# A change to a kernel

A Trainium2 kernel in raw Bass. Each change is traced through the code before it is run; then its result is given, and at the end why.

## The inputs

From the reference program:

~~~python
kernel_name = 'mk_adj_ffn_d1_adj_r2_6eced2'
~~~

The reference program's inputs, by name, type and shape:

~~~text
x: float32 [2048, 512]
adj: float32 [2048, 2048]
L0_ffn_shared_w1: float32 [1024, 512]
L0_ffn_shared_w2: float32 [512, 1024]
L0_ffn_expert_w1: float32 [8, 1024, 512]
L0_ffn_expert_w2: float32 [8, 512, 1024]
L0_ffn_router_w: float32 [8, 512]
L0_ffn_ln_gamma: float32 [512]
L0_ffn_ln_beta: float32 [512]
~~~

## The kernel

This version passes the check below. Parts that the changes do not touch are left out, as marked.

~~~python
from contextlib import ExitStack
import concourse.bass as bass
from concourse import mybir
ALU = mybir.AluOpType
ACT = mybir.ActivationFunctionType
F32 = mybir.dt.float32
F16 = mybir.dt.float16
BF16 = mybir.dt.bfloat16
I32 = mybir.dt.int32
I16 = mybir.dt.int16
AX_X = mybir.AxisListType.X
ds = bass.ds
P = 128
N = 2048
D = 512
F = 1024
E = 8
UNITS = E + 1
NT = N // P
DB = D // P
FB = F // P
EPS = 1e-5
QMIN = 1e-5
Z_GROUPS = [(0, 8, (0, 1, 2, 3, 4, 5, 6, 7)), (8, 4, (0, 1, 2, 3)), (12, 4, (0, 1, 4, 5))]
Y_GROUPS = [(0, 6), (6, 6), (12, 4)]
G0_COLS = Z_GROUPS[0][1] * P
REST = N - G0_COLS
UNROLL = 4
A_SCALE = 256.0
U_SCALE = 16.0
CHUNK = 1024
CHUNKS = UNITS * F * D // (P * CHUNK)
ROUNDS = 4
ROUND_STEPS = 2 * NT // ROUNDS
EARLY = 6
EARLY_W1 = 2
EARLY0 = CHUNKS - ROUNDS * EARLY
MACROS = 12
STEPS = len(Y_GROUPS) * NT // MACROS
IDLE = 8
MIXED = 4
ROUTED_TILES = N // P + E - 1
TILES = NT + ROUTED_TILES
BASE_W = D + 1
RING = 6
AHEAD = RING - 1
PAD = N
ROUTE_TILE = 12
def build(nc, x, adj, adj_t, w1, w2, router_t, gamma, beta, out):
    with ExitStack() as ctx:
        def sb(name, shape, dt):
            return ctx.enter_context(nc.sbuf_tensor(name, shape, dt))
        def sem(name):
            return ctx.enter_context(nc.semaphore(name))
        x1_dram = nc.dram_tensor("x1_scratch", [N, D], F32, kind="Internal").ap()
        h_dram = nc.dram_tensor("h_scratch", [N + P, 2 * D], F16, kind="Internal").ap()
        base_dram = nc.dram_tensor("base_scratch", [N + P, BASE_W], F32, kind="Internal").ap()
        s2_dram = nc.dram_tensor("s2_scratch", [UNITS, D], F32, kind="Internal").ap()
# ... lines 59 to 62 left out
        HALF = REST // 2
# ... lines 64 to 66 left out
        a_in = region[:, o:o + 4 * 2 * N].bitcast(F32).rearrange("p (b n) -> p b n", b=4); o += 8 * N
        t_in = region[:, o:o + 2 * 2 * N].bitcast(F32).rearrange("p (b n) -> p b n", b=2)
# ... lines 69 to 71 left out
        xhat = zreg[:, :].bitcast(F32).rearrange("p (t d) -> p t d", t=NT)
# ... lines 73 to 79 left out
        HL = Y_GROUPS[0][1] * P
# ... lines 81 to 93 left out
        SLOTS = 4
# ... lines 95 to 98 left out
        part = [work[:, 0:2 * HALF], work[:, 2 * HALF:4 * HALF], hb[:, 0, :], hb[:, 1, :]]
        part = [v.rearrange("p (h n) -> p h n", h=2) for v in part]
# ... lines 101 to 107 left out
        mv4 = sb("mv4", [P, UNROLL, 2], F32)
        r4 = sb("r4", [P, 4, UNROLL], F32)
# ... lines 110 to 113 left out
        power = sb("power", [P, UNROLL], F32)
# ... lines 115 to 126 left out
        def late(shape, dt=F32):
            n = 1
            for v in shape:
                n *= v
            words = n if dt != F16 else n // 2
            v = zf[:, taken[0]:taken[0] + words]
            taken[0] += words
            v = v.bitcast(dt) if dt != F32 else v
            return v.rearrange("p (a b) -> p a b", a=shape[0]) if len(shape) == 2 else v
# ... lines 136 to 163 left out
        before = sb("before", [P, E, E], F32)
        unit = sb("unit", [1, TILES], I32)
        bank = [ctx.enter_context(nc.psum_tensor(f"bank{i}", [P, 512], F32)) for i in range(8)]
# ... lines 167 to 175 left out
        x_in = [sem("x_in0"), sem("x_in1")]
        small_in = sem("small_in")
        a_loaded = [sem(f"a_loaded{i}") for i in range(4)]
        t_loaded = [sem(f"t_loaded{i}") for i in range(2)]
# ... lines 180 to 182 left out
        xh_seq = sem("xh_seq")
        xab_ok = sem("xab_ok")
        nm_ok = sem("nm_ok")
        xv_ok = sem("xv_ok")
        xr_ok = sem("xr_ok")
        xc_ok = sem("xc_ok")
        xn_ok = sem("xn_ok")
        sum_ok = sem("sum_ok")
        rest_ok = sem("rest_ok")
        shi_ok = sem("shi_ok")
        slo_ok = sem("slo_ok")
        deg_seq = sem("deg_seq")
        deg_ok = sem("deg_ok")
        deg_root = sem("deg_root")
        dinv_ok = sem("dinv_ok")
        uhi_ok = sem("uhi_ok")
# ... lines 199 to 270 left out
        adj_j = adj.rearrange("(j p) n -> j p n", p=P)
        adjt_j = adj_t.rearrange("(j p) n -> j p n", p=P)
        x_t = x.rearrange("(t p) d -> p t d", p=P)
# ... lines 274 to 276 left out
        XOPS = 2 * UNROLL
        LN_OPS = 3
        WOPS = 3
        EARLY_CHUNKS = ROUNDS * EARLY + 2 * EARLY_W1
        SHARED_CHUNKS = EARLY_CHUNKS + 4 * STEPS
        S2_FROM = (CHUNKS - 32, 0, 0)
        def slot_count(n, b):
            return (n - b) * 8
        def early_count(rnd):
            return EARLY if rnd < 2 else EARLY + EARLY_W1
        def early(rnd, s):
            if isinstance(rnd, int) and rnd < 2:
                return EARLY * rnd + s, 2, EARLY0 + EARLY * rnd + s
            q = 2 * EARLY + (EARLY + EARLY_W1) * (rnd - 2) + s
            return (q, 1, EARLY_W1 * (rnd - 2) + s) if s < EARLY_W1 else (q, 2, EARLY0 + EARLY * rnd + s - EARLY_W1)
        def early_at(q):
            rnd = 0
            while q >= early_count(rnd):
                q -= early_count(rnd)
                rnd += 1
            return early(rnd, q)
        def by_dma(q):
            return isinstance(q, int) and q < EARLY_CHUNKS and q % 2 == 1
        def turn_count(q):
            return q // 2 + 1 if isinstance(q, int) and q < EARLY_CHUNKS else q + 1 - EARLY_CHUNKS // 2
        def turn_bank(q, b):
            return q // 2 % 2 if isinstance(q, int) and q < EARLY_CHUNKS else b
        def later(g, m, s):
            q = EARLY_CHUNKS + STEPS * m + s
            if s == STEPS - 1:
                return q, 2, m
            if isinstance(m, int) and m == MIXED and s == STEPS - 2:
                return q, 2, EARLY0 - 1
            before = m <= MIXED if isinstance(m, int) else g == 0
            return q, 1, (2 * EARLY_W1 if before else 2 * EARLY_W1 - 1) + (STEPS - 1) * m + s
        block = ctx.enter_context(nc.Block())
        @block.sync
        def _(sp):
            def load_a(j, s, first):
                if not first:
                    sp.wait_ge(slo_ok, j - 3)
                sp.dma_start(a_in[:, s, :], adj_j[ds(j, 1), :, :].rearrange("a p n -> (a p) n")).then_inc(a_loaded[s], 16)
                if not (first and s < 2):
                    sp.wait_ge(rest_ok, j - 1)
                sp.dma_start(t_in[:, s % 2, :], adjt_j[ds(j, 1), :, :].rearrange("a p n -> (a p) n")
                             ).then_inc(t_loaded[s % 2], 16)
            load_a(0, 0, True)
            sp.dma_start(xhat[:, 0:UNROLL, :], x_t[:, 0:UNROLL, :]).then_inc(x_in[0], 16)
            def load_x(batch):
                sp.dma_start(xhat[:, ds(UNROLL * batch, UNROLL), :], x_t[:, ds(UNROLL * batch, UNROLL), :]
                             ).then_inc(x_in[1], 16)
            load_a(1, 1, True)
            load_x(1)
            for s in range(2, UNROLL):
                load_a(s, s, True)
            with sp.Fori(1, NT // UNROLL - 1) as i:
                for s in range(UNROLL):
                    load_a(UNROLL * i + s, s, False)
                    if s == 0:
                        load_x(i + 1)
            for s in range(UNROLL):
                load_a(NT - UNROLL + s, s, False)
            sp.dma_start(gb[:, 0, :], gamma.rearrange("(a d) -> a d", a=1).to_broadcast([P, D])).then_inc(small_in, 16)
            sp.dma_start(gb[:, 1, :], beta.rearrange("(a d) -> a d", a=1).to_broadcast([P, D])).then_inc(small_in, 16)
            sp.dma_start(rt[:, :, :], router_t.rearrange("(b p) e -> p b e", p=P)).then_inc(small_in, 16)
            def turn(q):
                q, kind, c = early_at(q)
                dst = (w1t if kind == 1 else w2t)[:, ds(c * CHUNK, CHUNK)]
                sp.wait_ge(tern_ok, q + 1)
                sp.dma_start(dst.bitcast(I16).rearrange("p (k r) -> p k r", r=P), steps16[:, q % 2, :], transpose=True
                             ).then_inc(turned, 16)
            def load_early(rnd, s):
                q, kind, c = early(rnd, s)
                if q >= 3:
                    sp.wait_ge(tern_ok, q - 2)
                    if by_dma(q - 3):
                        turn(q - 3)
                if kind == 1:
                    sp.dma_start(raw_early[q % 3].rearrange("p (a d) -> p a d", a=2),
                                 w1_c[c, :, :, :]).then_inc(early_loaded[q % 3], 16)
                else:
                    sp.dma_start(raw_early[q % 3], w2_c[c, :, :]).then_inc(early_loaded[q % 3], 16)
            def load_w(chunk, b):
                q, kind, c = chunk
                sp.wait_ge(tern_ok, q - 1)
                if kind == 1:
                    sp.dma_start(raw[:, b, :].rearrange("p (a d) -> p a d", a=2),
                                 w1_c[ds(c, 1), :, :, :].rearrange("c p b d -> (c p) b d")).then_inc(raw_loaded[b], 16)
                else:
                    sp.dma_start(raw[:, b, :], w2_c[ds(c, 1), :, :].rearrange("c p f -> (c p) f")
                                 ).then_inc(raw_loaded[b], 16)
# ... lines 368 to 370 left out
            def macro(g, m, first):
# ... lines 372 to 385 left out
                if g == 0:
                    if first:
                        sp.wait_ge(z_acc, 3)
                    sp.dma_start(xg_r[:, ds(3 * m, 3), :], x_t[:, ds(3 * m, 3), :]).then_inc(xg_in, 16)
            sp.wait_ge(z_acc, 1)
            def columns_of(n):
                return ht[n % RING].rearrange("p (k t) -> p k t", t=P)
            def load_shared(n):
                if n >= RING:
                    sp.wait_ge(m1_ok, n - RING + 1)
                    sp.wait_ge(r_ok, n - RING + 1)
                elif n >= 4:
                    sp.wait_ge(tr_ok, 2 * CHUNKS - EARLY_CHUNKS // 2)
                else:
                    sp.wait_ge(p2_step, 2 * NT + 2 * n + 2)
                sp.wait_ge(h_stored[n % 2], 16 * (n // 2) + 16)
                sp.dma_start(columns_of(n), h_dram[n * P:(n + 1) * P, :], transpose=True).then_inc(ht_in[n % RING], 16)
            def load_routed(n):
                sp.wait_ge(hrow_got[n % SLOTS], 16 * ((n - NT) // SLOTS) + 16)
                sp.wait_ge(m1_ok, n - RING + 1)
                sp.dma_start(columns_of(n), hslot[n % SLOTS], transpose=True).then_inc(ht_in[n % RING], 16)
# ... lines 407 to 434 left out
            def load_scale(n, b):
                u = sp.value_load(unit[0:1, ds(n, 1)], min_val=0, max_val=UNITS - 1)
                sp.wait_ge(y_ok, n - 1)
                sp.dma_start(s2bc[:, b, :], s2_dram[ds(u, 1), :].to_broadcast([P, D])).then_inc(s2_in[b], 16)
# ... lines 439 to 446 left out
        def _(pool):
            def pool_wait(s, value):
                pool.wait_ge(s, value)
                pool.sem_inc(pool_waits, 1)
            nc.gpsimd.memset(ident[:], 0.0).then_inc(const0, 1)
            nc.gpsimd.memset(ident2[:], 0.0).then_inc(const0, 1)
            nc.gpsimd.memset(ones[:], 1.0).then_inc(const0, 1)
            nc.gpsimd.memset(before[:, :, :], 1.0).then_inc(const0, 1)
            nc.gpsimd.memset(s2[:, :], 0.0).then_inc(const0, 1)
            pool.wait_ge(const0, 5)
            nc.gpsimd.affine_select(out=ident[:], in_=ident[:], compare_op=ALU.not_equal, fill=1.0, base=0,
                                    pattern=[[-1, P]], channel_multiplier=1).then_inc(consts, 1)
            nc.gpsimd.affine_select(out=ident2[:], in_=ident2[:], compare_op=ALU.not_equal, fill=2.0 * A_SCALE,
                                    base=0, pattern=[[-1, P]], channel_multiplier=1).then_inc(consts, 1)
            nc.gpsimd.affine_select(out=tri[:], in_=ones[:], compare_op=ALU.is_gt, fill=0.0, base=0,
                                    pattern=[[1, P]], channel_multiplier=-1).then_inc(consts, 1)
            nc.gpsimd.memset(unit[:, 0:NT], 0).then_inc(consts, 1)
            nc.gpsimd.memset(power[:, :], -0.5).then_inc(consts, 1)
            nc.gpsimd.affine_select(out=before[:, :, :], in_=before[:, :, :], compare_op=ALU.is_gt, fill=0.0, base=0,
                                    pattern=[[1, E], [-1, E]], channel_multiplier=0).then_inc(consts, 1)
            nc.gpsimd.iota(first_of[:, :], pattern=[[-1, E]], base=E, channel_multiplier=0,
                           allow_small_or_imprecise_dtypes=True).then_inc(consts, 1)
            pool.wait_ge(consts, 7)
            def x_root(batch):
                pool.wait_ge(xv_ok, batch + 1)
                nc.gpsimd.tensor_tensor(r4[:, 1, :], r4[:, 0, :], power[:, :], ALU.pow).then_inc(xr_ok, 1)
            def degree_root(j, b):
                pool.wait_ge(deg_ok, j + 1)
                nc.gpsimd.tensor_tensor(dv[:, b, 3:4], dv[:, b, 2:3], power[:, 0:1], ALU.pow).then_inc(deg_root, 1)
            degree_root(0, 0)
            x_root(0)
            with pool.Fori(0, NT // UNROLL - 1) as i:
                for s in range(UNROLL):
                    degree_root(UNROLL * i + s + 1, (s + 1) % 2)
                x_root(i + 1)
            for s in range(UNROLL - 1):
                degree_root(NT - UNROLL + s + 1, (s + 1) % 2)
            def norm_pair(t, alone=False):
                for r in range(2):
                    pool.wait_ge(ln_var, t + r + 1)
                    nc.gpsimd.tensor_tensor(rb[:, :, 1], rb[:, :, 0], power[:, 0:2], ALU.pow).then_inc(ln_root, 1)
                for b in range(2):
                    pool.wait_ge(ln_normed, t + b + 1)
                    nc.gpsimd.tensor_tensor(xb[:, b, :], xb[:, b, :], gb[:, 0, :], ALU.mult).then_inc(h_seq, 1)
                    pool.wait_ge(h_seq, t + b + 1)
                    nc.gpsimd.tensor_tensor(xb[:, b, :], xb[:, b, :], gb[:, 1, :], ALU.add).then_inc(h_ok, 1)
                for b in range(2):
                    if alone:
                        pool.wait_ge(h_ok, t + b + 1)
                        pool.wait_ge(h_stored[b], slot_count(t + b, b))
                        nc.gpsimd.tensor_copy(hb[:, b, 0:D], xb[:, b, :]).then_inc(hhi_ok, 1)
                    pool.wait_ge(hhi_ok, t + b + 1)
                    nc.gpsimd.tensor_tensor(hb[:, b, D:2 * D], xb[:, b, :], hb[:, b, 0:D],
                                            ALU.subtract).then_inc(hlo_ok, 1)
                for b in range(2):
                    pool_wait(hlo_ok, t + b + 1)
                    pool.dma_start(h_dram[ds((t + b) * P, P), :], hb[:, b, :]).then_inc(h_stored[b], 16)
            pool.wait_ge(small_in, 48)
            with pool.Fori(0, Y_GROUPS[2][0] // 2) as i:
                norm_pair(2 * i)
            norm_pair(12, True)
            norm_pair(14, True)
            pool.wait_ge(hlo_ok, NT)
            for b in range(2):
                pool.wait_ge(h_stored[b], 16 * NT // 2)
            nc.gpsimd.memset(zero_row, 0.0).then_inc(zero_ok, 1)
            pool.wait_ge(zero_ok, 1)
            pool.dma_start(h_dram[N:N + P, :], zero_row[:, 0:D].bitcast(F16)).then_inc(pads_stored, 16)
            pool.dma_start(base_dram[N:N + P, :], zero_row).then_inc(pads_stored, 16)
            nc.gpsimd.iota(tile_no, pattern=[[1, ROUTED_TILES]], base=0, channel_multiplier=0,
                           allow_small_or_imprecise_dtypes=True).then_inc(route_consts, 1)
            nc.gpsimd.iota(tok_pad, pattern=[[P, NT]], base=-PAD, channel_multiplier=1,
                           allow_small_or_imprecise_dtypes=True).then_inc(route_consts, 1)
            pool.wait_ge(tr_ok, 2 * CHUNKS - EARLY_CHUNKS // 2)
            nc.gpsimd.iota(lane_no, pattern=[[1, P], [0, NT]], base=0, channel_multiplier=0,
                           allow_small_or_imprecise_dtypes=True).then_inc(route_consts, 1)
            pool.wait_ge(pads_stored, 32)
            pool.wait_ge(lst_ok, 1)
            def tokens(n):
                return bass.IndirectOffsetOnAxis(ap=lst[:, n - NT:n - NT + 1], axis=0)
            def gather_h(n):
                if n >= NT + SLOTS:
                    pool_wait(ht_in[(n - SLOTS) % RING], 16 * ((n - SLOTS) // RING) + 16)
                pool.indirect_dma_start(out=hslot[n % SLOTS], out_offset=None, in_=h_dram,
                                        in_offset=tokens(n)).then_inc(hrow_got[n % SLOTS], 16)
            def gather_base(n):
                pool.indirect_dma_start(out=base_t[:, n % 2, :], out_offset=None, in_=base_dram,
                                        in_offset=tokens(n)).then_inc(base_got[n % 2], 16)
            def scatter(n):
                pool_wait(y_ok, n + 1)
                pool.indirect_dma_start(out=out, out_offset=tokens(n), in_=o_t[:, n % 2, :], in_offset=None,
                                        bounds_check=N - 1, oob_is_err=False).then_inc(out_stored[n % 2], 16)
            for n in range(NT, NT + SLOTS):
                gather_h(n)
            pool.wait_ge(gate_stored, 16)
            for b in range(2):
                pool_wait(y_stored[b], 16 * NT // 2)
# ... lines 544 to 552 left out
            for b in range(2):
                pool.wait_ge(out_stored[b], 16 * ((ROUTED_TILES + 1 - b) // 2))
        @block.scalar
        def _(act):
            def high_s(j, b, first):
                act.wait_ge(sum_ok, j + 1)
                if not first:
                    act.wait_ge(p1_step, j - 1)
                    act.wait_ge(slo_ok, j - 1)
                nc.scalar.activation(hl_z[:, b % 2, 0, :], a_in[:, b, 0:G0_COLS], ACT.Copy, scale=A_SCALE).then_inc(shi_ok, 1)
            def high_u(i, s):
                j = UNROLL * i + s
                xj = xhat[:, ds(j, 1), :].rearrange("p a d -> p (a d)")
                act.wait_ge(xc_ok, i + 1)
                nc.scalar.activation(xj, xj, ACT.Identity, bias=r4[:, 3, s:s + 1], scale=r4[:, 2, s:s + 1]).then_inc(xn_ok, 1)
                act.wait_ge(dinv_ok, j + 1)
                act.wait_ge(xn_ok, j + 1)
                nc.scalar.activation(u_hi[:, ds(j * D, D)], xj, ACT.Copy, scale=dinv[:, ds(j, 1)]).then_inc(uhi_ok, 1)
            def x_moment(batch, k):
                s = k % UNROLL
                n = 2 * UNROLL * (batch - 1) + k
                if k == 0:
                    act.wait_ge(x_in[1], 16 * batch)
                if not (isinstance(batch, int) and batch == 1 and k == 0):
                    act.wait_ge(xab_ok, n)
                xt = xhat[:, ds(UNROLL * batch + s, 1), :].rearrange("p a d -> p (a d)")
                if k < UNROLL:
                    nc.scalar.activation(junk[:, :], xt, ACT.Copy, accum_out=xsum[:, 0, s:s + 1]).then_inc(xab_ok, 1)
                else:
                    act.wait_ge(nm_ok, batch + 1)
                    nc.scalar.activation(junk[:, :], xt, ACT.Square, bias=mv4[:, s, 0:1],
                                         accum_out=xsum[:, 1, s:s + 1]).then_inc(xab_ok, 1)
            BEFORE = {3: (6, 7)}
            AFTER = {0: (0, 1, 2), 1: (3,), 2: (4, 5)}
            def stream_round(i, last):
                for s in range(UNROLL):
                    if not last:
                        for k in BEFORE.get(s, ()):
                            x_moment(i + 1, k)
                    high_s(UNROLL * i + s, s, isinstance(i, int) and i == 0 and s < 2)
                    high_u(i, s)
                    if not last:
                        for k in AFTER.get(s, ()):
                            x_moment(i + 1, k)
            for i in range(NT // UNROLL):
                stream_round(i, i == NT // UNROLL - 1)
            def part_high(k):
                if k < 2:
                    act.wait_ge(rest_ok, NT)
                    act.wait_ge(p1_step, NT - 1)
                elif k >= 4:
                    act.wait_ge(rest_step, k - 3)
                nc.scalar.activation(part[k % 4][:, 0, :], kept[:, k // NT, k % NT, :], ACT.Copy,
                                     scale=A_SCALE).then_inc(parthi_ok, 1)
            def z_high(g):
                t0, count, banks = Z_GROUPS[g]
                act.wait_ge(z_acc, g + 1)
                for k in range(count):
                    nc.scalar.activation(z_hi[:, t0 + k, :], acc[banks[k]], ACT.Copy,
                                         scale=dinvz[:, t0 + k:t0 + k + 1]).then_inc(zhi_ok, 1)
            def sums(chunk, b, src, first=False):
                q, kind, c = chunk
                if not first:
                    act.wait_ge(tern_ok, q - 1)
                for a in range(2):
                    if not (isinstance(q, int) and q == 0 and a == 0):
                        act.wait_ge(abs_ok, 2 * q + a)
                    nc.scalar.activation(junk[:, :], src[:, a * D:(a + 1) * D], ACT.Abs,
                                         accum_out=asum[:, b, a:a + 1]).then_inc(abs_ok, 1)
            def store_w(chunk, b):
                q, kind, c = chunk
                dst = (w1t if kind == 1 else w2t)[:, ds(c * CHUNK, CHUNK)]
                if by_dma(q):
                    act.wait_ge(turned, 16 * (q // 2) + 16)
                    nc.scalar.activation(dst, dst.bitcast(I16), ACT.Sign).then_inc(wt_ok, 1)
                    return
                act.wait_ge(tr_ok, turn_count(q))
                nc.scalar.activation(dst, pst16[turn_bank(q, b)], ACT.Sign).then_inc(wt_ok, 1)
# ... lines 631 to 634 left out
            LAG = 3
# ... lines 636 to 690 left out
            def h_high(t, b):
                act.wait_ge(h_ok, t + 1)
                if not (isinstance(t, int) and t < 2):
                    act.wait_ge(h_stored[b], slot_count(t, b))
                nc.scalar.activation(hb[:, b, 0:D], xb[:, b, :], ACT.Copy).then_inc(hhi_ok, 1)
            def store_x1(g, xg):
                t0, count = Y_GROUPS[g]
                for k in range(0, count, 2):
                    act.wait_ge(x1_ok, t0 + k + 2)
                    act.dma_start(x1_t[:, t0 + k:t0 + k + 2, :], xg[:, k:k + 2, :]).then_inc(x1_stored, 16)
            s2_rows = s2_dram.rearrange("u (c k r) -> k (u c) r", k=4, r=32)
            def store_s2(part, c0, c1, base):
                act.wait_ge(s2t_ok, part + 1)
                for k in range(4):
                    act.dma_start(s2_rows[k, c0:c1, :], s2t[32 * k + c0 - base:32 * k + c1 - base, :]
                                  ).then_inc(s2_stored[part], 16)
            store_w(early(ROUNDS - 1, early_count(ROUNDS - 1) - LAG), (EARLY_CHUNKS - LAG) % 2)
            act.wait_ge(rest_step, 2 * NT - 2)
# ... lines 709 to 731 left out
            def tile(n, b, lead):
                for half in range(2):
                    act.wait_ge(pre_ok, 2 * n + half + 1)
                    if lead >= 1:
                        act.wait_ge(h1lo_ok, 2 * n + half - 1)
                    cols = slice(half * 512, half * 512 + 512)
                    nc.scalar.activation(h1[:, cols], pre[:, cols], ACT.Silu).then_inc(h1_ok, 1)
                    if lead >= 2:
                        act.wait_ge(m2_ok, n - 1)
                    if lead == 1:
                        act.wait_ge(ln_seq, 5 * 12 + 6)
                        act.wait_ge(x1_stored, 16 * NT // 2)
                    act.wait_ge(h1_ok, 2 * n + half + 1)
                    nc.scalar.activation(h1hl[:, b, 0, cols], h1[:, cols], ACT.Copy, scale=U_SCALE).then_inc(h1hi_ok, 1)
            def shared_store(n, b):
                act.wait_ge(y_ok, n + 1)
                act.dma_start(base_dram[ds(n * P, P), 0:D], base_t[:, b, 0:D]).then_inc(y_stored[b], 16)
            def store_gate():
                act.wait_ge(gate_ok, 1)
                act.dma_start(base_dram[0:N, D:D + 1].rearrange("(t p) a -> p (t a)", p=P), gate,
                              allow_slow_non_contiguous=True).then_inc(gate_stored, 16)
            def next_base(n, b):
                act.wait_ge(y_stored[b], 8 * (n - b))
                act.dma_start(base_t[:, b, 0:D], x1_t[:, ds(n, 1), :].rearrange("p a d -> p (a d)")
                              ).then_inc(base_in[b], 16)
            def shared_tile(n, r):
                tile(n, r % 2, min(n, 2) if isinstance(n, int) else 2)
                if not (isinstance(n, int) and n < 2):
                    next_base(n, r % 2)
                if not (isinstance(n, int) and n == 0):
                    shared_store(n - 1, (r + 1) % 2)
# ... lines 763 to 782 left out
        def _(dve):
            def chained(ins, s, value):
                ins.then_inc(s, 1)
                dve.wait_ge(s, value)
            dve.wait_ge(consts, 7)
            def x_stats(batch, s):
                t = UNROLL * batch + s
                chained(nc.vector.bn_stats(st4[:, s, :], xhat[:, ds(t, 1), :].rearrange("p a d -> p (a d)")),
                        xh_seq, XOPS * batch + 2 * s + 1)
                dve.sem_inc(dve_waits, 1)
                nc.vector.bn_aggr(mv4[:, s, :], st4[:, s, :]).then_inc(xh_seq, 1)
            def x_first():
                dve.wait_ge(xh_seq, XOPS)
                nc.vector.tensor_scalar(r4[:, 0, :], mv4[:, :, 1], EPS, None, ALU.add).then_inc(xv_ok, 1)
                chained(nc.vector.tensor_scalar(mv4[:, :, 0], mv4[:, :, 0], -1.0, None, ALU.mult), nm_ok, 1)
            def x_mean(batch):
                dve.wait_ge(xab_ok, 2 * UNROLL * batch - UNROLL)
                nc.vector.tensor_scalar(mv4[:, :, 0], xsum[:, 0, :], -1.0 / D, None, ALU.mult).then_inc(nm_ok, 1)
            def x_var(batch):
                dve.wait_ge(xab_ok, 2 * UNROLL * batch)
                nc.vector.tensor_scalar(r4[:, 0, :], xsum[:, 1, :], 1.0 / D, EPS, ALU.mult, ALU.add).then_inc(xv_ok, 1)
            def x_scales(batch, first):
                dve.wait_ge(xr_ok, batch + 1)
                if not first:
                    dve.wait_ge(nm_ok, batch + 1)
                    dve.wait_ge(xn_ok, UNROLL * batch)
                nc.vector.tensor_scalar(r4[:, 2, :], r4[:, 1, :], U_SCALE, None, ALU.mult)
                nc.vector.scalar_tensor_tensor(out=r4[:, 3, :], in0=mv4[:, :, 0], scalar=U_SCALE, in1=r4[:, 1, :],
                                               op0=ALU.mult, op1=ALU.mult).then_inc(xc_ok, 1)
            def sums_of(j, s):
                b = s % 2
                dve.wait_ge(a_loaded[s], 4 * (j - s) + 16)
                dve.wait_ge(t_loaded[b], 8 * (j - b) + 16)
                nc.vector.scalar_tensor_tensor(out=a_in[:, s, 0:G0_COLS], in0=a_in[:, s, 0:G0_COLS], scalar=1.0,
                                               in1=t_in[:, b, 0:G0_COLS], op0=ALU.mult, op1=ALU.add,
                                               accum_out=rs[:, b, 0:1]).then_inc(sum_ok, 1)
                halves = lambda v: v.rearrange("p (g n) -> p g n", g=2)
                nc.vector.scalar_tensor_tensor(out=kept[:, :, ds(j, 1), :].rearrange("p g j n -> p g (j n)"),
                                               in0=halves(a_in[:, s, G0_COLS:N]), scalar=1.0,
                                               in1=halves(t_in[:, b, G0_COLS:N]), op0=ALU.mult, op1=ALU.add,
                                               accum_out=rs[:, b, 1:2]).then_inc(rest_ok, 1)
                deg, safe = dv[:, b, 1:2], dv[:, b, 2:3]
                dve.wait_ge(sum_ok, j + 1)
                dve.wait_ge(rest_ok, j + 1)
                chained(nc.vector.tensor_scalar(deg, rs[:, b, 0:1], rs[:, b, 1:2], 0.5, ALU.add, ALU.mult), deg_seq, j + 1)
                nc.vector.tensor_scalar(safe, deg, 1.0, 1e-30, ALU.add, ALU.max).then_inc(deg_ok, 1)
            def dinv_of(j, b):
                deg, root = dv[:, b, 1:2], dv[:, b, 3:4]
                dve.wait_ge(deg_root, j + 1)
                nc.vector.scalar_tensor_tensor(out=dinv[:, ds(j, 1)], in0=deg, scalar=-1.0, in1=root,
                                               op0=ALU.is_gt, op1=ALU.mult).then_inc(dinv_ok, 1)
            def lows(j, s):
                b = s % 2
                dve.wait_ge(shi_ok, j + 1)
                nc.vector.scalar_tensor_tensor(out=hl_z[:, b, 1, :], in0=a_in[:, s, 0:G0_COLS], scalar=A_SCALE,
                                               in1=hl_z[:, b, 0, :], op0=ALU.mult, op1=ALU.subtract).then_inc(slo_ok, 1)
                xj = xhat[:, ds(j, 1), :].rearrange("p a d -> p (a d)")
                dve.wait_ge(uhi_ok, j + 1)
                nc.vector.scalar_tensor_tensor(out=u_lo[:, ds(j * D, D)], in0=xj, scalar=dinv[:, ds(j, 1)],
                                               in1=u_hi[:, ds(j * D, D)], op0=ALU.mult,
                                               op1=ALU.subtract).then_inc(ulo_ok, 1)
            def stream_round(i, last):
                for s in range(UNROLL):
                    j = UNROLL * i + s
                    more = s < UNROLL - 1 or not last
                    first = isinstance(i, int) and i == 0 and s == 0
                    if first:
                        lows(j, s)
                    if more:
                        sums_of(j + 1, (s + 1) % UNROLL)
                    if not last and s == 2:
                        x_mean(i + 1)
                    if not last and s == 3:
                        x_var(i + 1)
                    if not first:
                        lows(j, s)
                    if more:
                        dinv_of(j + 1, (s + 1) % 2)
                if not last:
                    x_scales(i + 1, False)
            sums_of(0, 0)
            dve.wait_ge(x_in[0], 16)
            for s in range(UNROLL):
                x_stats(0, s)
            x_first()
            dinv_of(0, 0)
            x_scales(0, True)
            stream_round(0, False)
            with dve.Fori(1, NT // UNROLL - 1) as i:
                stream_round(i, False)
            stream_round(NT // UNROLL - 1, True)
            dve.wait_ge(dinv_ok, NT)
            nc.vector.tensor_scalar(dinvz[:, :], dinv[:, :], 0.5 / A_SCALE, None, ALU.mult).then_inc(dinvz_ok, 1)
            def part_low(k):
                dve.wait_ge(parthi_ok, k + 1)
                nc.vector.scalar_tensor_tensor(out=part[k % 4][:, 1, :], in0=kept[:, k // NT, k % NT, :],
                                               scalar=A_SCALE, in1=part[k % 4][:, 0, :], op0=ALU.mult,
                                               op1=ALU.subtract).then_inc(partlo_ok, 1)
            def z_low(g):
                t0, count, banks = Z_GROUPS[g]
                dve.wait_ge(z_acc, g + 1)
                for k in range(count):
                    dve.wait_ge(zhi_ok, t0 + k + 1)
                    nc.vector.scalar_tensor_tensor(out=z_lo[:, t0 + k, :], in0=acc[banks[k]],
                                                   scalar=dinvz[:, t0 + k:t0 + k + 1], in1=z_hi[:, t0 + k, :],
                                                   op0=ALU.mult, op1=ALU.subtract).then_inc(zlo_ok, 1)
            def ternary(chunk, b, src, first=False):
                q, kind, c = chunk
# ... lines 891 to 894 left out
                else:
                    k, width, scale, total = 1, F, s2[:, ds(c, 1)], thr[:, b, 1, 1:2]
                    nc.vector.tensor_scalar(total, asum[:, b, 0:1], asum[:, b, 1:2], None, ALU.add).then_inc(w_seq, 1)
                    n += 1
                    dve.wait_ge(w_seq, base + n)
                nc.vector.tensor_scalar(scale, total, 1.0 / width, QMIN, ALU.mult, ALU.max)
                nc.vector.tensor_scalar(thr[:, b, 0, 0:k], total, 1.0 / width, QMIN, ALU.mult, ALU.max).then_inc(w_seq, 1)
                n += 1
                dve.wait_ge(w_seq, base + n)
# ... lines 904 to 923 left out
            def early_round(rnd):
                for s in range(ROUND_STEPS):
                    k = ROUND_STEPS * rnd + s + 2
                    if k < 2 * NT:
                        part_low(k)
                    if s < early_count(rnd):
                        q = early(rnd, s)[0]
                        ternary(early(rnd, s), q % 2, raw_early[q % 3], q < 2)
# ... lines 932 to 938 left out
            early_round(3)
            def turn_s2(part, done):
                dve.wait_ge(tern_ok, done)
                if part:
                    dve.wait_ge(s2_stored[part - 1], 64)
                nc.vector.transpose(s2t[:, :], s2[:, S2_FROM[part]:S2_FROM[part] + 32]).then_inc(s2t_ok, 1)
            def norm_parts(part, t):
                if isinstance(t, int) and t >= 12:
                    x1 = [xg_z[:, t - 12 + b, :] for b in range(2)]
# ... lines 948 to 953 left out
                if part:
                    src = [xb[:, b, :] for b in range(2)]
                    dve.wait_ge(ln_root, t + part)
                    for b in range(2):
                        nc.vector.tensor_scalar(src[b], x1[b] if part == 1 else src[b], mvb[:, b, 0:1], rb[:, b, 1:2],
                                                ALU.subtract, ALU.mult).then_inc(ln_seq if part == 1 else ln_normed, 1)
                if part == 2:
                    return
# ... lines 962 to 970 left out
                dve.wait_ge(ln_seq, n + 4)
                nc.vector.tensor_scalar(rb[:, :, 0], mvb[:, :, 1], EPS, None, ALU.add).then_inc(ln_var, 1)
            def low(g, J, b):
                nc_ = Y_GROUPS[g][1] * P
                src, dst = at[:, b, 0:nc_], hl[:, b, :, 0:nc_]
                if g == 2:
                    src, dst = at_end[:, (J - 2 * NT) % 3, :], hl_end[:, (J - 2 * NT) % 3, :, :]
                dve.wait_ge(athi_ok, J + 1)
                nc.vector.scalar_tensor_tensor(out=dst[:, 1, :], in0=src, scalar=A_SCALE, in1=dst[:, 0, :],
                                               op0=ALU.mult, op1=ALU.subtract).then_inc(atlo_ok, 1)
            NORM_STEPS = {0: (), 1: (0, 1, 2), 2: (0, 2, 3)}
            def macro(g, m, norm_t=None, x1_from=None):
                for s in range(STEPS):
                    b = s % 2
                    if not (isinstance(m, int) and m == 0 and s < 2) and (s != 1 or x1_from is None):
                        low(g, STEPS * m + s, b)
                    if s == 0 and x1_from is not None:
                        x1_of_group(g - 1, x1_from)
                        low(g, STEPS * m + 1, 1)
                    if not (isinstance(m, int) and m == IDLE):
                        ternary(later(g, m - (g == 2), s), b, raw[:, b, :])
                    if norm_t is not None and s in NORM_STEPS[g]:
                        norm_parts(NORM_STEPS[g].index(s), norm_t)
            def x1_of_group(g, xg):
                t0, count = Y_GROUPS[g]
                x_rows = xg if g < 2 else raw[:, :, :].rearrange("p b (t d) -> p (b t) d", d=D)
                if g < 2:
                    dve.wait_ge(xg_in, 16 * Y_GROUPS[2][0] // 3)
                dve.wait_ge(p2_step, NT * (g + 1))
                for k in range(count):
                    if g == 2 and k % 2 == 0:
                        dve.wait_ge(xz_in[k // 2], 16)
                    nc.vector.scalar_tensor_tensor(out=xg[:, k, :], in0=acc[k], scalar=1.0 / (A_SCALE * U_SCALE),
                                                   in1=x_rows[:, k, :], op0=ALU.mult, op1=ALU.add).then_inc(x1_ok, 1)
            r_n = [0]
            def rstep(ins):
                r_n[0] += 1
                chained(ins, r_seq, r_n[0])
# ... lines 1009 to 1030 left out
            LO = 2
            def tile(n, b, shared, lead, u, between=()):
                for half in range(2):
                    dve.wait_ge(m1_ok, n + 1)
                    if lead >= 1:
                        dve.wait_ge(h1_ok, 2 * n + half - 1)
                    nc.vector.tensor_tensor(
                        pre[:, half * 512:(half + 1) * 512].rearrange("p (f t) -> p f t", f=4),
# ... lines 1039 to 1049 left out
            def route(n):
                row = lambda v: v[:, ds(n, 1), :].rearrange("p a e -> p (a e)")
                dve.wait_ge(r_ok, n + 1)
                chained(nc.vector.tensor_reduce(row(lg), ps_r[:, 0:3 * E].rearrange("p (a e) -> p e a", e=E),
                                                AX_X, ALU.add), l_seq, LO * n + 1)
                chained(nc.vector.tensor_reduce(mx[:, ds(n, 1)], row(lg), AX_X, ALU.max), l_seq, LO * n + 2)
                nc.vector.scalar_tensor_tensor(out=row(key), in0=row(lg), scalar=mx[:, ds(n, 1)], in1=first_of[:, :],
                                               op0=ALU.is_equal, op1=ALU.mult).then_inc(l_ok, 1)
# ... lines 1058 to 1076 left out
            def shared_tile(n, r, routes=(), between=()):
                lead = min(n, 2) if isinstance(n, int) else 2
                tile(n, r % 2, True, lead, 0, between)
                if not (isinstance(n, int) and n == 0):
                    output(n - 1, (r + 1) % 2, True, min(n - 1, 2) if isinstance(n, int) else 2)
                for t in routes:
                    route(t)
# ... lines 1084 to 1097 left out
            def rs_(ins):
                q[0] += 1
                chained(ins, rt_seq, q[0])
# ... lines 1101 to 1124 left out
            def mark_lanes():
                dve.wait_ge(route_consts, 3)
                nc.vector.tensor_tensor(lane_hot, lane_no, rr[:, 0:1, :].to_broadcast([P, P, NT]),
                                        ALU.is_equal).then_inc(slots_ok, 1)
# ... lines 1129 to 1142 left out
            def list_of_tokens():
                dve.wait_ge(list_ok, 1)
                nc.vector.tensor_scalar(lst, ps_list, float(PAD), None, ALU.add).then_inc(lst_ok, 1)
# ... lines 1146 to 1149 left out
            def load_unit(n):
                return dve.value_load(unit[0:1, ds(n, 1)], min_val=0, max_val=UNITS - 1)
# ... lines 1152 to 1169 left out
            def parts(dst, a_hi, a_lo, b_hi, b_lo, start):
                nc.tensor.matmul(dst, a_hi, b_hi, start=start, stop=False, skip_group_check=True)
                nc.tensor.matmul(dst, a_hi, b_lo, start=False, stop=False, skip_group_check=True)
                return nc.tensor.matmul(dst, a_lo, b_hi, start=False, stop=False, skip_group_check=True)
            def block_j(j, s, start):
                pe.wait_ge(ulo_ok, j + 1)
                for k in range(Z_GROUPS[0][1]):
                    c = slice(k * P, (k + 1) * P)
                    last = parts(acc[k], hl_z[:, s % 2, 0, c], hl_z[:, s % 2, 1, c], u_hi[:, ds(j * D, D)],
                                 u_lo[:, ds(j * D, D)], start)
                last.then_inc(p1_step, 1)
            pe.wait_ge(consts, 7)
            def add_identity(g, u, start, tiles=None, left=()):
                t0, count, banks = Z_GROUPS[g]
                for k in tiles or range(count):
                    t = t0 + k
                    if k < len(left):
                        pe.wait_ge(zlo_ok, left[k])
                    last = nc.tensor.matmul(acc[banks[k]], ident2[:, :], u[:, t * D:(t + 1) * D], start=start,
                                            stop=False, skip_group_check=True)
                return last
# ... lines 1191 to 1273 left out
            def columns_in(n):
                pe.wait_ge(ht_in[n % RING], 16 * (n // RING) + 16)
# ... lines 1276 to 1289 left out
            def logits(n):
                columns_in(n)
                if n:
                    pe.wait_ge(l_ok, n)
                for d in range(DB):
                    for h in range(2):
                        c = (h * DB + d) * P
                        last = nc.tensor.matmul(ps_r[:, 0:3 * E], ht[n % RING][:, c:c + P],
                                                r3[:, d, :, :].rearrange("p a e -> p (a e)"),
                                                start=(d == 0 and h == 0), stop=False, skip_group_check=True)
                last.then_inc(r_ok, 1)
# ... lines 1301 to 1315 left out
            def load_unit(n):
                return pe.value_load(unit[0:1, n:n + 1], min_val=0, max_val=UNITS - 1)
# ... lines 1318 to 1367 left out
def kernel(x, adj, L0_ffn_shared_w1, L0_ffn_shared_w2, L0_ffn_expert_w1, L0_ffn_expert_w2, L0_ffn_router_w,
# ... lines 1369 to 1383 left out
    args = [nc.dram_tensor(f"in_{k}", v.shape, mybir.dt.from_np(v.dtype), kind="ExternalInput").ap()
            for k, v in arrays.items()]
    out = nc.dram_tensor("out", (N, D), F32, kind="ExternalOutput").ap()
# ... lines 1387 to 1390 left out
~~~

## The check

Each version is built for the chip and then run in the instruction-level simulator with its race detector on. The run must end, and the outputs must be finite and agree with the reference within bounds. A version can fail by a data race, a semaphore race, a deadlock, NaN or inf, wrong values, a read of memory that it has not written, or a refusal by the build. The simulator fills memory that was never written with NaN and refuses most reads of bytes that still belong to an earlier tile. The race detector takes semaphore waits and drains, with what follows from them, as order. Queue order serves between TensorE's matmuls and transposes, except in the row-tile case below; on another engine it does not order a compute instruction's write after an earlier compute instruction's read, whatever the distance. It also counts as data races, when nothing orders them, two engines on one PSUM bank and 32-partition quadrant, reads included; two matmuls from different row tiles of one tiling mode into one bank and quadrant; and two Pool instructions in which different Q7 cores both read or both write the same 16 partitions, the cores being counted from each operand's start partition. A wait on an engine's compute instruction covers its earlier compute instructions. Most reads of SBUF or PSUM bytes last written under another tensor's name are refused, padding included.

## Change 1, to the kernel above

~~~diff
--- before.py
+++ after.py
@@ -189,6 +189,9 @@
         xn_ok = sem("xn_ok")
         sum_ok = sem("sum_ok")
         rest_ok = sem("rest_ok")
+        first_half = sem("first_half")
+        first_rest = sem("first_rest")
+        x_rest = sem("x_rest")
         shi_ok = sem("shi_ok")
         slo_ok = sem("slo_ok")
         deg_seq = sem("deg_seq")
@@ -320,15 +323,19 @@
                     sp.wait_ge(rest_ok, j - 1)
                 sp.dma_start(t_in[:, s % 2, :], adjt_j[ds(j, 1), :, :].rearrange("a p n -> (a p) n")
                              ).then_inc(t_loaded[s % 2], 16)
-            load_a(0, 0, True)
-            sp.dma_start(xhat[:, 0:UNROLL, :], x_t[:, 0:UNROLL, :]).then_inc(x_in[0], 16)
+            for c in (slice(0, G0_COLS), slice(G0_COLS, N)):
+                half = first_half if c.start == 0 else first_rest
+                sp.dma_start(a_in[:, 0, c], adj_j[0, :, c]).then_inc(half, 16)
+                sp.dma_start(t_in[:, 0, c], adjt_j[0, :, c]).then_inc(half, 16)
+            sp.dma_start(xhat[:, 0:1, :], x_t[:, 0:1, :]).then_inc(x_in[0], 16)
             def load_x(batch):
                 sp.dma_start(xhat[:, ds(UNROLL * batch, UNROLL), :], x_t[:, ds(UNROLL * batch, UNROLL), :]
                              ).then_inc(x_in[1], 16)
             load_a(1, 1, True)
+            sp.dma_start(xhat[:, 1:UNROLL, :], x_t[:, 1:UNROLL, :]).then_inc(x_rest, 16)
+            load_a(2, 2, True)
             load_x(1)
-            for s in range(2, UNROLL):
-                load_a(s, s, True)
+            load_a(3, 3, True)
             with sp.Fori(1, NT // UNROLL - 1) as i:
                 for s in range(UNROLL):
                     load_a(UNROLL * i + s, s, False)
@@ -468,13 +475,17 @@
                            allow_small_or_imprecise_dtypes=True).then_inc(consts, 1)
             pool.wait_ge(consts, 7)
             def x_root(batch):
-                pool.wait_ge(xv_ok, batch + 1)
+                pool.wait_ge(xv_ok, batch + 2)
                 nc.gpsimd.tensor_tensor(r4[:, 1, :], r4[:, 0, :], power[:, :], ALU.pow).then_inc(xr_ok, 1)
+            def x_first_root(part, c):
+                pool.wait_ge(xv_ok, part + 1)
+                nc.gpsimd.tensor_tensor(r4[:, 1, c], r4[:, 0, c], power[:, c], ALU.pow).then_inc(xr_ok, 1)
             def degree_root(j, b):
                 pool.wait_ge(deg_ok, j + 1)
                 nc.gpsimd.tensor_tensor(dv[:, b, 3:4], dv[:, b, 2:3], power[:, 0:1], ALU.pow).then_inc(deg_root, 1)
             degree_root(0, 0)
-            x_root(0)
+            x_first_root(0, slice(0, 1))
+            x_first_root(1, slice(1, UNROLL))
             with pool.Fori(0, NT // UNROLL - 1) as i:
                 for s in range(UNROLL):
                     degree_root(UNROLL * i + s + 1, (s + 1) % 2)
@@ -563,7 +574,7 @@
             def high_u(i, s):
                 j = UNROLL * i + s
                 xj = xhat[:, ds(j, 1), :].rearrange("p a d -> p (a d)")
-                act.wait_ge(xc_ok, i + 1)
+                act.wait_ge(xc_ok, 1 if j == 0 else i + 2)
                 nc.scalar.activation(xj, xj, ACT.Identity, bias=r4[:, 3, s:s + 1], scale=r4[:, 2, s:s + 1]).then_inc(xn_ok, 1)
                 act.wait_ge(dinv_ok, j + 1)
                 act.wait_ge(xn_ok, j + 1)
@@ -579,11 +590,12 @@
                 if k < UNROLL:
                     nc.scalar.activation(junk[:, :], xt, ACT.Copy, accum_out=xsum[:, 0, s:s + 1]).then_inc(xab_ok, 1)
                 else:
-                    act.wait_ge(nm_ok, batch + 1)
+                    act.wait_ge(nm_ok, batch + 2)
                     nc.scalar.activation(junk[:, :], xt, ACT.Square, bias=mv4[:, s, 0:1],
                                          accum_out=xsum[:, 1, s:s + 1]).then_inc(xab_ok, 1)
             BEFORE = {3: (6, 7)}
             AFTER = {0: (0, 1, 2), 1: (3,), 2: (4, 5)}
+            AFTER_FIRST = {1: (0, 1), 2: (2, 3, 4, 5)}
             def stream_round(i, last):
                 for s in range(UNROLL):
                     if not last:
@@ -592,7 +604,7 @@
                     high_s(UNROLL * i + s, s, isinstance(i, int) and i == 0 and s < 2)
                     high_u(i, s)
                     if not last:
-                        for k in AFTER.get(s, ()):
+                        for k in (AFTER if i else AFTER_FIRST).get(s, ()):
                             x_moment(i + 1, k)
             for i in range(NT // UNROLL):
                 stream_round(i, i == NT // UNROLL - 1)
@@ -791,31 +803,41 @@
                         xh_seq, XOPS * batch + 2 * s + 1)
                 dve.sem_inc(dve_waits, 1)
                 nc.vector.bn_aggr(mv4[:, s, :], st4[:, s, :]).then_inc(xh_seq, 1)
-            def x_first():
-                dve.wait_ge(xh_seq, XOPS)
-                nc.vector.tensor_scalar(r4[:, 0, :], mv4[:, :, 1], EPS, None, ALU.add).then_inc(xv_ok, 1)
-                chained(nc.vector.tensor_scalar(mv4[:, :, 0], mv4[:, :, 0], -1.0, None, ALU.mult), nm_ok, 1)
+            def x_first(part, c):
+                dve.wait_ge(xh_seq, 2 * c.stop)
+                nc.vector.tensor_scalar(r4[:, 0, c], mv4[:, c, 1], EPS, None, ALU.add).then_inc(xv_ok, 1)
+                chained(nc.vector.tensor_scalar(mv4[:, c, 0], mv4[:, c, 0], -1.0, None, ALU.mult), nm_ok, part + 1)
+            def x_first_scales(part, c):
+                dve.wait_ge(xr_ok, part + 1)
+                nc.vector.tensor_scalar(r4[:, 2, c], r4[:, 1, c], U_SCALE, None, ALU.mult)
+                nc.vector.scalar_tensor_tensor(out=r4[:, 3, c], in0=mv4[:, c, 0], scalar=U_SCALE, in1=r4[:, 1, c],
+                                               op0=ALU.mult, op1=ALU.mult).then_inc(xc_ok, 1)
             def x_mean(batch):
                 dve.wait_ge(xab_ok, 2 * UNROLL * batch - UNROLL)
                 nc.vector.tensor_scalar(mv4[:, :, 0], xsum[:, 0, :], -1.0 / D, None, ALU.mult).then_inc(nm_ok, 1)
             def x_var(batch):
                 dve.wait_ge(xab_ok, 2 * UNROLL * batch)
                 nc.vector.tensor_scalar(r4[:, 0, :], xsum[:, 1, :], 1.0 / D, EPS, ALU.mult, ALU.add).then_inc(xv_ok, 1)
-            def x_scales(batch, first):
-                dve.wait_ge(xr_ok, batch + 1)
-                if not first:
-                    dve.wait_ge(nm_ok, batch + 1)
-                    dve.wait_ge(xn_ok, UNROLL * batch)
+            def x_scales(batch):
+                dve.wait_ge(xr_ok, batch + 2)
+                dve.wait_ge(nm_ok, batch + 2)
+                dve.wait_ge(xn_ok, UNROLL * batch)
                 nc.vector.tensor_scalar(r4[:, 2, :], r4[:, 1, :], U_SCALE, None, ALU.mult)
                 nc.vector.scalar_tensor_tensor(out=r4[:, 3, :], in0=mv4[:, :, 0], scalar=U_SCALE, in1=r4[:, 1, :],
                                                op0=ALU.mult, op1=ALU.mult).then_inc(xc_ok, 1)
             def sums_of(j, s):
                 b = s % 2
-                dve.wait_ge(a_loaded[s], 4 * (j - s) + 16)
-                dve.wait_ge(t_loaded[b], 8 * (j - b) + 16)
+                opening = isinstance(j, int) and j == 0
+                if opening:
+                    dve.wait_ge(first_half, 32)
+                else:
+                    dve.wait_ge(a_loaded[s], 4 * (j - s) + (16 if s else 0))
+                    dve.wait_ge(t_loaded[b], 8 * (j - b) + (16 if b else 0))
                 nc.vector.scalar_tensor_tensor(out=a_in[:, s, 0:G0_COLS], in0=a_in[:, s, 0:G0_COLS], scalar=1.0,
                                                in1=t_in[:, b, 0:G0_COLS], op0=ALU.mult, op1=ALU.add,
                                                accum_out=rs[:, b, 0:1]).then_inc(sum_ok, 1)
+                if opening:
+                    dve.wait_ge(first_rest, 32)
                 halves = lambda v: v.rearrange("p (g n) -> p g n", g=2)
                 nc.vector.scalar_tensor_tensor(out=kept[:, :, ds(j, 1), :].rearrange("p g j n -> p g (j n)"),
                                                in0=halves(a_in[:, s, G0_COLS:N]), scalar=1.0,
@@ -831,43 +853,60 @@
                 dve.wait_ge(deg_root, j + 1)
                 nc.vector.scalar_tensor_tensor(out=dinv[:, ds(j, 1)], in0=deg, scalar=-1.0, in1=root,
                                                op0=ALU.is_gt, op1=ALU.mult).then_inc(dinv_ok, 1)
-            def lows(j, s):
+            def low_s(j, s):
                 b = s % 2
                 dve.wait_ge(shi_ok, j + 1)
                 nc.vector.scalar_tensor_tensor(out=hl_z[:, b, 1, :], in0=a_in[:, s, 0:G0_COLS], scalar=A_SCALE,
                                                in1=hl_z[:, b, 0, :], op0=ALU.mult, op1=ALU.subtract).then_inc(slo_ok, 1)
+            def low_u(j):
                 xj = xhat[:, ds(j, 1), :].rearrange("p a d -> p (a d)")
                 dve.wait_ge(uhi_ok, j + 1)
                 nc.vector.scalar_tensor_tensor(out=u_lo[:, ds(j * D, D)], in0=xj, scalar=dinv[:, ds(j, 1)],
                                                in1=u_hi[:, ds(j * D, D)], op0=ALU.mult,
                                                op1=ALU.subtract).then_inc(ulo_ok, 1)
+            def stream_step(i, s, last):
+                j = UNROLL * i + s
+                more = s < UNROLL - 1 or not last
+                if more:
+                    sums_of(j + 1, (s + 1) % UNROLL)
+                if not last and s == 2:
+                    x_mean(i + 1)
+                if not last and s == 3:
+                    x_var(i + 1)
+                low_s(j, s)
+                low_u(j)
+                if more:
+                    dinv_of(j + 1, (s + 1) % 2)
             def stream_round(i, last):
                 for s in range(UNROLL):
-                    j = UNROLL * i + s
-                    more = s < UNROLL - 1 or not last
-                    first = isinstance(i, int) and i == 0 and s == 0
-                    if first:
-                        lows(j, s)
-                    if more:
-                        sums_of(j + 1, (s + 1) % UNROLL)
-                    if not last and s == 2:
-                        x_mean(i + 1)
-                    if not last and s == 3:
-                        x_var(i + 1)
-                    if not first:
-                        lows(j, s)
-                    if more:
-                        dinv_of(j + 1, (s + 1) % 2)
+                    stream_step(i, s, last)
                 if not last:
-                    x_scales(i + 1, False)
+                    x_scales(i + 1)
+            one, others = slice(0, 1), slice(1, UNROLL)
             sums_of(0, 0)
             dve.wait_ge(x_in[0], 16)
-            for s in range(UNROLL):
+            x_stats(0, 0)
+            x_first(0, one)
+            low_s(0, 0)
+            dinv_of(0, 0)
+            x_first_scales(0, one)
+            dve.wait_ge(x_rest, 16)
+            x_stats(0, 1)
+            low_u(0)
+            for s in range(2, UNROLL):
                 x_stats(0, s)
-            x_first()
-            dinv_of(0, 0)
-            x_scales(0, True)
-            stream_round(0, False)
+            x_first(1, others)
+            sums_of(1, 1)
+            x_first_scales(1, others)
+            for s in range(1, UNROLL - 1):
+                low_s(s, s)
+                dinv_of(s, s % 2)
+                low_u(s)
+                sums_of(s + 1, s + 1)
+            x_mean(1)
+            dinv_of(UNROLL - 1, 1)
+            stream_step(0, UNROLL - 1, False)
+            x_scales(1)
             with dve.Fori(1, NT // UNROLL - 1) as i:
                 stream_round(i, False)
             stream_round(NT // UNROLL - 1, True)
~~~

### Trace

1. The hunks in order.
 - Three semaphores are added: first_half, first_rest, x_rest.
 - SP: tile 0 of a_in/t_in arrives in two column halves. xhat row 0 goes on x_in[0] and rows 1..3 on x_rest. load_x(1) moves after load_a(2).
 - Pool: x_root waits xv_ok at batch+2, and x_first_root handles columns 0:1 and 1:4 of r4.
 - ACT: the xc_ok and nm_ok thresholds shift, and AFTER_FIRST delays batch 1's moments.
 - DVE: x_first and x_first_scales work by part, x_scales is shifted, and sums_of has an opening case.
 - DVE: lows splits into low_s and low_u, and round 0 is written out by hand.

2. Tile 0 loads. `sp.dma_start(a_in[:, 0, c], adj_j[0, :, c]).then_inc(half, 16)` and its t_in twin bring first_half to 32 and first_rest to 32. sums_of(0,0) waits 32 on first_half before reading columns 0:1024, and 32 on first_rest before the rest. Could two DMAs on one semaphore satisfy a partial count? The DMA notes of the Trainium skill say only the full increment means the data landed. 32 is the whole sum ever posted, so both have landed.

3. Shifted load counts. Tile 0 no longer increments a_loaded[0] or t_loaded[0].
 - Tile 4, s=0: 4*4+0 = 16, the first increment. Tile 8: 32. Tile 12: 48.
 - a_loaded[1], tile 1: 16; tile 5: 32.
 - t_loaded[0], tile 2: 8*2+0 = 16; tile 4: 32; tile 14: 112, the seventh load.
 - t_loaded[1], tile 1: 16; tile 3: 32; tile 15: 128, the eighth.
 All agree.

4. Slot reuse. load_a(2,2,True) overwrites t_in slot 0 after rest_ok >= 1. That increment follows both DVE reads of tile 0. load_a(3) waits rest_ok >= 2, and load_a(4) waits slo_ok >= 1 and rest_ok >= 3. low_s(0,0) increments slo_ok to 1 after waiting for shi_ok 1, so ACT's read of a_in slot 0 is over, and the rest read precedes it on DVE.

5. Part counts on DVE. x_stats(0,0) takes xh_seq to 1, then 2, and x_first(0, one) waits 2*1 = 2. x_stats(0,1), (0,2), (0,3) chain on 3, 5, 7 and end at 8, and x_first(1, others) waits 2*4 = 8. Its writes are r4[:,0,1:4] and mv4[:,1:4,0]. xv_ok becomes 1 then 2, and nm_ok 1 then 2, with chained values part+1. Pool's roots wait 1 and 2, giving xr_ok 1 and 2. x_first_scales waits the same and makes xc_ok 1 and 2. Every element of power, r4 and mv4 used has a writer: consts 7 for power, and bn_aggr for mv4.

6. Does ACT's in-place normalisation meet a DVE read of the same row? high_u(0,0) waits xc_ok 1, after x_stats(0,0). High_u(0,1..3) wait `i + 2` = 2, after all stats. Row 0 is rewritten while rows 1..3 arrive by DMA, but those bytes are disjoint. Batch 1 gives xc_ok 3, awaited as 1+2, and batch 3 gives 5, awaited as 5.

7. Walk of round 0 for a cycle.
 - DVE: sums_of(0), stats 0, x_first(0), then low_s(0) on shi_ok 1. ACT's high_s(0) needs only sum_ok 1.
 - dinv_of(0) needs deg_root 1, Pool's first instruction after the constants. Then come the scales, then x_rest, which SP issues with no wait before it.
 - low_u(0) needs uhi_ok 1, which needs xc_ok 1 and dinv_ok 1; both are earlier.
 - x_first(1) frees Pool's second root. sums_of(1) posts deg_ok 2. Scales follow.
 - s=1: low_s(1), dinv_of(1), low_u(1), sums_of(2). s=2: low_s(2), with high_s(2) needing p1_step 1 and slo_ok 1, then dinv_of(2), low_u(2), sums_of(3).

8. x_mean(1) waits xab_ok 4. AFTER_FIRST issues moments 0,1 after high_u(0,1) and 2,3,4,5 after high_u(0,2). From other engines, moments 0..3 need x_in[1] only, and load_x(1) follows a rest_ok >= 1 wait. Moment 4 waits nm_ok batch+2 = 3, posted by x_mean(1), so ACT waits on an item DVE reaches after moment 3. dinv_of(3) then waits deg_root 4, which Pool supplies from deg_ok 4. stream_step(0,3) runs sums_of(4), whose load needs slo_ok 1 and rest_ok 3, both met. x_var(1) needs xab_ok 8, and moments 6,7 come before high_s(3). low_s(3) needs high_s(3): p1_step 2 from PE block 1 with ulo_ok 2. dinv_of(4) has deg_ok 5. x_scales(1) waits xr_ok 3, nm_ok 3, xn_ok 4. No cycle appears.

9. Does x_mean(1) overwrite mv4[:,:,0] while x_first_scales may still read it? DVE queue order does not order that. The awaited xab_ok 4 comes from ACT after high_u(0,1) waited xc_ok 2, so both scale operations are complete. x_var writing r4[:,0,:] is ordered after Pool by the xr_ok 2 wait. Pool's batch 1 write of r4[:,1,:] waits xv_ok 3, posted behind that same xab_ok chain. x_scales overwrites r4 rows 2 and 3 after xn_ok 4.

10. dv slots: sums_of(2) rewrites dv[:,0,1:2], read by dinv_of(0). low_u(1) before it waited uhi_ok 2, which follows ACT's wait on dinv_ok 2. sums_of(3) is covered by the same count for dinv_of(1). sums_of(4) sits behind low_u(2), uhi_ok 3, hence dinv_ok 3. sums_of(5) sits behind uhi_ok 4. rs reads are closed by the chained deg_seq.

11. PE: block_j(j) waits ulo_ok j+1, and low_s(j) precedes low_u(j) on DVE in every written order, so hl_z lows are included. low_s(2) rewriting hl_z slot 0 is behind shi_ok 3, whose ACT instruction waited p1_step 1.

12. x_in[1] under load_x(1) and load_x(2): could ACT's wait for 16 be met by a mixture? load_x(2) is issued after rest_ok 3, which does not wait for ACT's moment 0. In the kernel before, load_x(2) stood behind the same waits and moment 0 behind no tighter ones. The change narrows the distance by one load and delays moment 0 behind high_u(0,1). Between the two x loads still lie load_a(3), load_a(4) and the wait for three rest sums. This is a residual risk, neither removed nor plainly created.

13. Operands: r4[:,0,c] is SBUF fp32 [P,1] or [P,3] on Pool and DVE, at start partition 0, and pow with power[:, c] has matching shape. The xhat slices match x_t's. Values are the same formulas per column. The total semaphore count has its declarations partly left out, but growth is three.

14. Weighing: every threshold that moved agrees with its increments, and no cycle or unordered overwrite was found. The riskiest new access is x_mean(1) writing mv4[:,:,0], closed by `dve.wait_ge(xab_ok, 2 * UNROLL * batch - UNROLL)` through ACT's xc_ok 2 wait. The x_in[1] pairing is the leftover doubt. The forecast is a pass.

Verdict before the run: it passes the check (chance of passing: 86 in 100).

### Result

The version failed with a semaphore race.

~~~text
SemaphoreRace: SP (I-100) increments semaphore 101:x_in1 from 16 to 32 and is not ordered after Activation (I-1492)'s wait for it >= 16, which can be met by SP (I-63) (incremented it to 16) and also by this update: on hardware the wait may pass after either.
~~~

## Trying a fix

SP (I-100) is `load_x(2)`, raising x_in1 from 16 to 32; SP (I-63) is `load_x(1)`. Activation (I-1492) is the wait for 16 in batch 1's moment 0. Before I-100, SP waits only for slo_ok 1 and rest_ok 3. The latter needs sums_of(2), hence the tile 2 loads. The old code issued load_x(1) before those loads, so their increments came behind its own. The change puts `load_x(1)` after `load_a(2, 2, True)`, which removes that order; moment 0 now follows high_u(0, 1), which rest_ok 3 does not await either. A repair can order each later x load behind the increments already counted. An SP wait on x_in[1] does so and keeps the new load order; moving load_x(1) back would not.

~~~diff
--- before.py
+++ after.py
@@ -341,4 +341,5 @@
                     load_a(UNROLL * i + s, s, False)
                     if s == 0:
+                        sp.wait_ge(x_in[1], 16 * i)
                         load_x(i + 1)
             for s in range(UNROLL):
~~~

At i = 1 SP waits for 16 before load_x(2), and at i = 2 for 32 before load_x(3), so every increment follows those that the ACT wait counts. The awaited load is already issued and depends on nothing later, so no cycle arises. Three x loads end at 48, matching batch 3. The main risk is another race from the reordered opening round that this message hid; the other moved counts recount cleanly. Chance of passing: 88 in 100.

The patched version passed the check.

The run confirms the race is gone; the patched version was not run on a chip. `sp.wait_ge(x_in[1], 16 * i)` cures the fault, but SP's later loads now wait for the previous x load to land. Moving `load_x(1)` before `load_a(2, 2, True)` could also mend it. "which rest_ok 3 does not await either" is wrong of high_u(0, 1): `low_u(1)` awaits uhi_ok 2 before `sums_of(2)`. Moment 0 is what goes unawaited.

## Why change 1 failed

An increment that a wait did not count is safe when it is ordered after the wait, or after the increments that the wait counted. After the change, both routes are closed for `load_x(2)`.

The route through the wait: `sums_of(2, 2)` now follows `low_u(1)`, which awaits uhi_ok 2. With `AFTER`, moment 0 would precede that ACT instruction; `AFTER_FIRST` puts it just behind.

The route through the counted increments protected the lines before the change, when only uhi_ok 1 was awaited by then. `load_x(1)` stood ahead of the tile 2 loads that `sums_of(2, 2)` awaits, and by the DMA page of the Trainium skill each engine's increment is a strongly ordered write.

The fault could show on a chip. The same page warns that two DMAs in flight on one semaphore can fill a count before the first has landed. ACT could then read stale xhat (not run).

The trace in hindsight. Step 12 found the right pair and left it as "a residual risk, neither removed nor plainly created". The last three words are false: the change created the risk. The step rated distance ("Between the two x loads still lie load_a(3), load_a(4)") where an ordering edge was needed. What counts is which load's completion is awaited: `sums_of(2, 2)` awaits tile 2, now issued ahead of `load_x(1)`.

The step itself said that rest_ok 3 "does not wait for ACT's moment 0", which rules out one route. It did not ask whether the other, through the increments of `load_x(1)`, was still there, and step 14 forecast a pass.

Step 2 applied the full-count rule correctly to first_half, whose 32 is the whole sum; x_in[1] keeps growing, so that closure does not extend to it.

To carry over. When a change delays a wait on a semaphore that successive DMAs share, or moves those loads, trace from the next load's own waits back either to an instruction after the delayed wait or to the increments that it counts; an edge that ends just before the wait, or at a load issued before the counted one, does not order them.
